# A change to a kernel

A Trainium2 kernel in Tile for eight cores. Each change is traced through the code before it is run; then its result is given, and at the end why.

## The kernel

This version passes the check below. Parts that the changes do not touch are left out, as marked.

~~~python
import numpy as np
import ml_dtypes
import concourse.bass as bass
import concourse.tile as tile
from concourse import mybir
from concourse.libnrt import ArmIdentity
from concourse.replica_groups import get_dma_mask_from_physical
BF = mybir.dt.bfloat16
F32 = mybir.dt.float32
I32 = mybir.dt.int32
AX = mybir.AxisListType
ALU = mybir.AluOpType
ACTF = mybir.ActivationFunctionType
ALL = ("core_a", "core_b", "hbm")
NTOK, C, HD, NH = 2304, 768, 64, 12
G = [list(range(8))]
LAM = 0.01
def input_shard_spec():
    return {
        "L1_conv_w1": (None, ALL, None, None),
        "L1_conv_b1": (None, ALL, None),
        "L1_conv_w2": (None, ALL, None, None),
        "L1_conv_b2": (None, ALL, None),
    }
def _bf(a):
    return np.ascontiguousarray(np.asarray(a, dtype=np.float64).astype(np.float32)).astype(ml_dtypes.bfloat16)
VBASE = [0, 13, 26, 40]
def _variant(c):
    return min(c // 5, 3)
def _constants():
    out = {}
    out["ident"] = _bf(np.eye(128))
    out["anti"] = _bf(np.eye(95)[::-1])
    k = np.arange(NTOK)
    kh, kw = k // 48, k % 48
    oh = np.zeros((63, NTOK))
    oh[62] = 1.0
    oh[kw, k] = 1.0
    base = np.array([VBASE[_variant(c)] for c in k // 128])
    oh[48 + kh - base, k] = 1.0
    out["onehot"] = _bf(oh)
    s = 1.0 / np.sqrt(48.0)
    w = np.arange(48)
    f = np.arange(25)
    fw = np.exp(-2j * np.pi * np.outer(w, f) / 48) * s
    m = np.zeros((2, 48, 25, 2, 2))
    for h2 in range(2):
        m[h2, :, :, 0, h2] = fw.real
        m[h2, :, :, 1, h2] = fw.imag
    out["dftw"] = _bf(m.reshape(96, 100))
    h = np.array([6 * R + 2 * mm + h2 for mm in range(3) for R in range(8) for h2 in range(2)])
    kh_ = np.arange(48)
    fh = np.exp(-2j * np.pi * np.outer(h, kh_) / 48) * s
    a = np.zeros((2, 48, 2, 2, 48))
    b = np.zeros_like(a)
    for q in range(2):
        a[q, :, 0, q, :] = fh.real
        a[q, :, 1, q, :] = fh.imag
        b[q, :, 0, q, :] = -fh.imag
        b[q, :, 1, q, :] = fh.real
    out["dfth_a"] = _bf(a.reshape(96, 192))
    out["dfth_b"] = _bf(b.reshape(96, 192))
    gh = np.conj(fh).T
    gh = gh.reshape(48, 24, 2)
    a = np.zeros((2, 48, 24, 2, 2, 2))
    b = np.zeros_like(a)
    for q in range(2):
        a[q, :, :, q, 0, :] = gh.real
        a[q, :, :, q, 1, :] = gh.imag
        b[q, :, :, q, 0, :] = -gh.imag
        b[q, :, :, q, 1, :] = gh.real
    out["idfth_a"] = _bf(a.reshape(96, 192))
    out["idfth_b"] = _bf(b.reshape(96, 192))
    al = np.full(25, 2.0)
    al[0] = al[24] = 1.0
    ang = 2 * np.pi * np.outer(f, w) / 48
    gr = al[:, None] * np.cos(ang) * s
    gi = -al[:, None] * np.sin(ang) * s
    gi[0] = 0
    gi[24] = 0
    m = np.zeros((25, 2, 2, 2, 48))
    for h2 in range(2):
        m[:, 0, h2, h2, :] = gr
        m[:, 1, h2, h2, :] = gi
    out["idftw"] = _bf(m.reshape(100, 96))
    return out
def kernel(tc, ins, outs):
    nc = tc.nc
    from contextlib import ExitStack
    with ExitStack() as es:
        _body(es, tc, nc, ins, outs[0])
def _body(es, tc, nc, ins, out):
    pid = nc.partition_id()
# ... lines 94 to 98 left out
    cp = es.enter_context(tc.tile_pool(name="const", bufs=1))
    ps1_pool = tc.tile_pool(name="ps1", bufs=8, space=bass.MemoryType.PSUM)
    ps1 = ps1_pool.__enter__()
    def one(name):
        return ps1.tile([128, 512], F32, tag="one", name=name)
    def load_const(k, eng=nc.gpsimd):
        h = consts[k]
        t = cp.tile(list(h.shape), BF, name="s_" + k)
        eng.dma_start(out=t[:], in_=h[:, :])
        return t
    x = ins["x"][0].rearrange("h w c -> (h w) c")
    wq = ins["L0_conv_qkv_w"].rearrange("(c p) (t h d) -> p c t h d", p=128, t=3, h=NH)
    qb = ins["L0_conv_qkv_b"].rearrange("(t h d o) -> d t h o", t=3, h=NH, o=1)
    xp = es.enter_context(tc.tile_pool(name="xch", bufs=1))
    wpool = es.enter_context(tc.tile_pool(name="wta", bufs=1))
    attn_pool = tc.tile_pool(name="attn", bufs=1, side="right")
    ap = attn_pool.__enter__()
    early_pool = tc.tile_pool(name="early", bufs=1, side="right")
    ep = early_pool.__enter__()
    NB, BT = 6, 384
    SQC = float(np.sqrt(C))
    xT = ep.tile([128, 6, NTOK], BF, name="xT")
    wraw = ep.tile([128, 6, 6, 64], BF, name="wraw")
    g1 = cp.tile([128, 6], BF, name="g1")
    nc.gpsimd.dma_start(out=g1[:], in_=ins["L0_conv_ln1_g"].rearrange("(c p) -> p c", p=128))
    g1f = cp.tile([128, 6], F32, name="g1f")
    def load_x(b):
        nc.sync.dma_start_transpose(out=xT[:, :, b * BT:(b + 1) * BT], in_=x[b * BT:(b + 1) * BT, :])
    def load_w(j):
        t, hd = [(0, hA), (0, hB), (1, hA), (1, hB), (2, hA), (2, hB)][j]
        nc.sync.dma_start(out=wraw[:, :, j, :], in_=wq[:, :, t, bass.ds(hd, 1), :].squeeze(2))
# ... lines 130 to 142 left out
    b1n = cp.tile([128, 6], BF, name="b1n")
    nc.sync.dma_start(out=b1n[:], in_=ins["L0_conv_ln1_b"].rearrange("(c p) -> p c", p=128))
    relp = ep.tile([95, 2, 64], BF, name="relp")
# ... lines 146 to 149 left out
    qvb = cp.tile([128, 3, 1], BF, name="qvb")
# ... lines 151 to 154 left out
    KA = ap.tile([128, NTOK], BF, name="KA")
    KB = ap.tile([128, NTOK], BF, name="KB")
    for K in (KA, KB):
        nc.sync.dma_start(out=K[64:127, :], in_=consts["onehot"][:, :])
    eps = cp.tile([128, 1], F32, name="eps")
    nc.gpsimd.memset(eps[:], 1e-5)
    nc.gpsimd.tensor_copy(out=g1f[:], in_=g1[:])
    ones = cp.tile([128, 512], BF, name="ones")
# ... lines 163 to 166 left out
    wg = ep.tile([128, 6 * 384], BF, tag="wgq", name="wg")[:].rearrange("p (c n) -> p c n", c=6)
    wc = ep.tile([128, 6, 385], BF, name="wc")
    nc.gpsimd.memset(wc[:, :, 384:385], 1.0)
    wr2 = wraw[:].rearrange("p c a d -> p c (a d)")
    def prep(j):
        js = slice(j * 128, (j + 1) * 128)
        if j < 2:
            for c in range(6):
                nc.scalar.activation(wg[:, c, js], wr2[:, c, js], ACTF.Copy, scale=g1f[:, c:c + 1])
            return
        return nc.vector.tensor_tensor(out=wg[:, :, js], in0=wr2[:, :, js],
                                in1=g1[:].unsqueeze(2).broadcast_to([128, 6, 128]), op=ALU.mult)
    def center(j):
        js = slice(j * 128, (j + 1) * 128)
        pw = one("pw")
        for c in range(6):
            nc.tensor.matmul(pw[:, 0:128], lhsT=ones[:, 0:128], rhs=wg[:, c, js], start=(c == 0), stop=(c == 5))
        wmean = ep.tile([128, 128], F32, name="wmean", bufs=2)
        nc.vector.tensor_scalar(out=wmean[:], in0=pw[:, 0:128], scalar1=-SQC / C, scalar2=None, op0=ALU.mult)
        return nc.vector.scalar_tensor_tensor(out=wc[:, :, js], in0=wg[:, :, js], scalar=SQC,
                                       in1=wmean[:].unsqueeze(1).broadcast_to([128, 6, 128]),
                                       op0=ALU.mult, op1=ALU.add)
    QA = [ap.tile([128, NTOK], BF, name=f"QA{v}") for v in range(4)]
    QB = [ap.tile([128, NTOK // 2], BF, name=f"QB{v}") for v in range(4)]
    for Q in QA:
        nc.vector.memset(Q[96:128, :], 0.0)
    for Q in QB:
        nc.gpsimd.memset(Q[96:128, :], 0.0)
    qraw = ep.tile([128, NTOK], BF, tag="wgq", name="qraw")
    rB = ep.tile([128, NTOK], F32, name="rB")
    V = ap.tile([128, 18, 2, 65], BF, name="V")
    nc.gpsimd.memset(V[:, :, :, 64:65], 1.0)
    def bsl(b):
        return slice(b * BT, (b + 1) * BT)
    rstds, pqs, sqrts = {}, {}, {}
    def square(b):
        sq = ep.tile([128, 6, BT], BF, name="sq", bufs=2)
        nc.scalar.activation(sq[:, 0:3, :], xT[:, 0:3, bsl(b)], ACTF.Square)
        nc.vector.tensor_tensor(out=sq[:, 3:6, :], in0=xT[:, 3:6, bsl(b)], in1=xT[:, 3:6, bsl(b)], op=ALU.mult)
        return sq
    def vpass(b, sq):
        pv = one("pv")
        pv3 = pv[:, 0:390].rearrange("p (t n) -> p t n", t=3)
        for t in range(3):
            ts = slice(b * BT + t * 128, b * BT + (t + 1) * 128)
            for c in range(6):
                nc.tensor.matmul(pv3[:, t, 0:129], lhsT=xT[:, c, ts], rhs=wc[:, c, 256:385],
                                 start=(c == 0), stop=(c == 5))
        for t in range(3):
            for c in range(6):
                nc.tensor.matmul(pv3[:, t, 129:130], lhsT=sq[:, c, t * 128:(t + 1) * 128], rhs=ones[:, 0:1],
                                 start=(c == 0), stop=(c == 5))
        st = ep.tile([128, 2, 3], F32, name="st", bufs=3)
        nc.vector.tensor_copy(out=st[:], in_=pv3[:, :, 128:130].rearrange("p t s -> p s t"))
        msq = ep.tile([128, 3], F32, name="msq", bufs=3)
        nc.vector.scalar_tensor_tensor(out=msq[:], in0=st[:, 0, :], scalar=-1.0 / C, in1=st[:, 0, :],
                                       op0=ALU.mult, op1=ALU.mult)
        nc.vector.tensor_tensor(out=msq[:], in0=msq[:], in1=st[:, 1, :], op=ALU.add)
        nc.vector.tensor_scalar(out=msq[:], in0=msq[:], scalar1=0.0, scalar2=C * 1e-5, op0=ALU.max, op1=ALU.add)
        std = ep.tile([128, 3], F32, name="std", bufs=3)
        sqrts[b] = nc.scalar.activation(std[:], msq[:], ACTF.Sqrt)
        rstd = ep.tile([128, 3], F32, name="rstd", bufs=3)
        nc.vector.reciprocal(out=rstd[:], in_=std[:])
        rhi = ep.tile([128, 3], BF, name="rhi", bufs=3)
        nc.vector.tensor_copy(out=rhi[:], in_=rstd[:])
        for t in range(3):
            nc.scalar.activation(V[:, b * 3 + t, :, 0:64], pv3[:, t, 0:128].rearrange("p (s d) -> p s d", s=2),
                                 ACTF.Copy, scale=rstd[:, t:t + 1])
        rstds[b] = rhi
    def qmm(b):
        pq = one("pq")
        for c in range(6):
            nc.tensor.matmul(pq[:, 0:BT], lhsT=wc[:, c, 0:128], rhs=xT[:, c, bsl(b)], start=(c == 0), stop=(c == 5))
        pqs[b] = pq
    def qevac(b):
        pr = one("pr")
        for t in range(3):
            nc.tensor.matmul(pr[:, t * 128:(t + 1) * 128], lhsT=rstds[b][:, t:t + 1].broadcast_to([128, 128]), rhs=ident[:], start=True, stop=True)
        nc.scalar.copy(rB[:, bsl(b)], pr[:, 0:BT])
        nc.vector.tensor_tensor(out=qraw[:, bsl(b)], in0=pqs[b][:, 0:BT], in1=rB[:, bsl(b)], op=ALU.mult)
    warm = cp.tile([1, 1], F32, name="warm")
    def qbias(b0, b1):
        bs = slice(b0 * BT, b1 * BT)
        nc.vector.tensor_scalar(out=QA[0][0:64, bs], in0=qraw[0:64, bs], scalar1=bias[0:64, 0:1], scalar2=None, op0=ALU.add)
        nc.vector.tensor_scalar(out=qraw[64:128, bs], in0=qraw[64:128, bs], scalar1=bias[64:128, 0:1], scalar2=None, op0=ALU.add)
    def kpass(b, bank=one):
        pk = bank("pk")
        for c in range(6):
            nc.tensor.matmul(pk[:, 0:BT], lhsT=wc[:, c, 128:256], rhs=xT[:, c, bsl(b)], start=(c == 0), stop=(c == 5))
        for s, K in enumerate((KA, KB)):
            hs = slice(s * 64, (s + 1) * 64)
            nc.vector.scalar_tensor_tensor(out=K[0:64, bsl(b)], in0=pk[hs, 0:BT], scalar=0.125,
                                           in1=rB[hs, bsl(b)], op0=ALU.mult, op1=ALU.mult)
    relT = cp.tile([64, 2, 95], BF, name="relT")
    relB = cp.tile([64, 71], BF, name="relB")
    bias = cp.tile([128, 3], F32, name="bias")
    sqs = {0: square(0)}
    prep(2)
    wcv = center(2)
    for b in range(NB):
        if b + 1 < NB:
            with tc.issue_after(wcv.ins):
                sqs[b + 1] = square(b + 1)
        vpass(b, sqs.pop(b))
        if b == 0:
            with tc.issue_after(wcv.ins):
                prep(0)
                center(0)
                prep(1)
                center(1)
        else:
            qmm(b - 1)
            qevac(b - 1)
        if b >= 3:
            qbias(0 if b == 3 else b - 1, b)
        if b >= 2:
            kpass(b - 2)
        if b == 2:
            pb = one("pb")
            for c in range(6):
                nc.tensor.matmul(pb[:, 0:1], lhsT=wr2[:, c, 0:128], rhs=b1n[:, c:c + 1], start=(c == 0), stop=(c == 5))
            for j in (1, 2):
                for c in range(6):
                    nc.tensor.matmul(pb[0:64, j:j + 1], lhsT=wraw[:, c, 3 + j, :], rhs=b1n[:, c:c + 1],
                                     start=(c == 0), stop=(c == 5))
            nc.vector.tensor_tensor(out=bias[:, 0:1], in0=pb[:, 0:1], in1=qvb[:, 0, :], op=ALU.add)
            nc.vector.tensor_tensor(out=bias[0:64, 1:3], in0=pb[0:64, 1:3], in1=qvb[0:64, 1:3, 0], op=ALU.add)
            prel = one("prel")
            for j in range(2):
                nc.tensor.matmul(prel[0:64, j * 128:j * 128 + 95], lhsT=relp[:, j, :], rhs=anti[:], start=True, stop=True)
            nc.vector.tensor_copy(out=relT[:], in_=prel[0:64, 0:256].rearrange("p (a b) -> p a b", a=2)[:, :, 0:95])
            nc.sync.dma_start(out=relB[:], in_=relT[:, 0, bass.ds(24 - half * 24, 71)])
    with tc.issue_after(sqrts[NB - 1].ins):
        nc.scalar.activation(warm[:], eps[0:1], ACTF.Exp)
    qmm(NB - 1)
    qevac(NB - 1)
    qbias(NB - 1, NB)
    nc.sync.dma_start(out=QB[0][0:64, :], in_=qraw[64:128, bass.ds(half * (NTOK // 2), NTOK // 2)])
    moves = {}
    def rel_units(s, Q, nh, bank):
        q3 = Q[0][0:64, :].rearrange("p (h w) -> p h w", w=48)
        rw3 = Q[0][64:112, :].rearrange("p (h w) -> p w h", w=48)
        relh = ap.tile([48, nh, 48], BF, name=f"relh{s}")
        nu = nh // 8
        wn = 48 // nu
        def rows(i):
            pr = bank()
            for k in range(max(8, wn)):
                if k < 8:
                    hh = i * 8 + k
                    tab = relT[:, 0, 47 - hh:95 - hh] if s == 0 else relB[:, 23 - hh:71 - hh]
                    nc.tensor.matmul(pr[0:48, k * 48:(k + 1) * 48], lhsT=tab, rhs=q3[:, hh, :], start=True, stop=True)
                if k < wn:
                    w = i * wn + k
                    nc.tensor.matmul(pr[64:112, k * nh:(k + 1) * nh],
                                     lhsT=relT[:, 1, 47 - w:95 - w], rhs=q3[:, :, w], start=True, stop=True)
            eng = nc.scalar.copy if s == 0 else nc.vector.tensor_copy
            eng(relh[:, i * 8:(i + 1) * 8, :].rearrange("p b w -> p (b w)"), pr[0:48, 0:384])
            nc.vector.tensor_copy(out=rw3[:, i * wn:(i + 1) * wn, :], in_=pr[64:112, 0:384].rearrange("p (b h) -> p b h", b=wn))
        def move_h():
            for v in range(4):
                n = 14 if v < 3 else 8
                moves[s] = nc.sync.dma_start(out=Q[v][112:112 + n, :],
                                             in_=relh[VBASE[v]:VBASE[v] + n].rearrange("p h w -> p (h w)"))
        def variants():
            nc.vector.tensor_copy(out=Q[1][0:112, :], in_=Q[0][0:112, :])
            nc.vector.tensor_copy(out=Q[2][0:112, :], in_=Q[0][0:112, :])
            if s == 0:
                nc.gpsimd.tensor_copy(out=Q[3][0:112, :], in_=Q[0][0:112, :])
            else:
                nc.vector.tensor_copy(out=Q[3][0:112, :], in_=Q[0][0:112, :])
        units = [lambda i=i: rows(i) for i in range(nu)]
        units.append(lambda: (move_h(), variants()))
        return units
    rel_a = rel_units(0, QA, 48, lambda: one("pr"))
    kpass(3)
    for u in rel_a:
        u()
    kpass(4)
    kpass(5)
    ps1_pool.__exit__(None, None, None)
    wp = wpool.tile([128, 4, 768], BF, name="wp")
    wpB = wpool.tile([128, 2, 768], BF, name="wpB")
    wpr = ins["L0_conv_proj_w"]
    for i in range(4):
        nc.sync.dma_start(out=wp[:, i, :], in_=wpr[i * 192:i * 192 + 128, :])
        nc.sync.dma_start(out=wpB[(i % 2) * 64:(i % 2 + 1) * 64, i // 2, :], in_=wpr[i * 192 + 128:(i + 1) * 192, :])
    xo = wpool.tile([97, 3, 768], BF, name="xo")
    identb = cp.tile([97, 96], BF, name="identb")
    nc.gpsimd.memset(identb[96:97, :], 1.0)
    nc.gpsimd.tensor_copy(out=identb[0:96, :], in_=ident[0:96, 0:96])
    for m in range(3):
        nc.sync.dma_start(out=xo[96:97, m, :], in_=ins["L0_conv_proj_b"][:].unsqueeze(0))
        nc.sync.dma_start(out=xo[0:96, m, :], in_=x[bass.ds(pid * 288 + m * 96, 96), :])
    pbr = wpool.tile([96, 768], BF, name="pbr")
    nc.sync.dma_start(out=pbr[:], in_=ins["L0_conv_mlp_b2"][:].unsqueeze(0).broadcast_to([96, 768]))
    g2 = cp.tile([128, 6], BF, name="g2")
    nc.sync.dma_start(out=g2[:], in_=ins["L0_conv_ln2_g"].rearrange("(c p) -> p c", p=128))
    b2n = cp.tile([128, 6], BF, name="b2n")
    nc.sync.dma_start(out=b2n[:], in_=ins["L0_conv_ln2_b"].rearrange("(c p) -> p c", p=128))
    g2f = cp.tile([128, 6], F32, name="g2f")
    nc.gpsimd.tensor_copy(out=g2f[:], in_=g2[:])
    b2f = cp.tile([128, 6], F32, name="b2f")
    nc.gpsimd.tensor_copy(out=b2f[:], in_=b2n[:])
    bm1 = cp.tile([128, 24], BF, name="bm1")
    nc.sync.dma_start(out=bm1[:], in_=ins["L0_conv_mlp_b1"].rearrange("(c p) -> p c", p=128))
    bm1f = cp.tile([128, 24], F32, name="bm1f")
    nc.gpsimd.tensor_copy(out=bm1f[:], in_=bm1[:])
    w2 = wpool.tile([128, 24, 768], BF, name="w2")
# ... lines 376 to 382 left out
    f1 = cp.tile([96, 2, 96], BF, name="f1")
    nc.sync.dma_start(out=f1[:], in_=ins["L1_conv_w1"][:, 0].rearrange("r i o -> i r o"))
    f1n = cp.tile([96, 2, 96], BF, name="f1n")
    nc.gpsimd.tensor_scalar(out=f1n[:, 0, :], in0=f1[:, 1, :], scalar1=-1.0, scalar2=None, op0=ALU.mult)
    nc.gpsimd.tensor_copy(out=f1n[:, 1, :], in_=f1[:, 0, :])
    f2 = cp.tile([97, 2, 96], BF, name="f2")
    nc.sync.dma_start(out=f2[0:96], in_=ins["L1_conv_w2"][:, 0].rearrange("r i o -> i r o"))
    nc.sync.dma_start(out=f2[96:97], in_=ins["L1_conv_b2"][:, 0, :].unsqueeze(0))
    f2n = cp.tile([96, 2, 96], BF, name="f2n")
    nc.gpsimd.tensor_scalar(out=f2n[:, 0, :], in0=f2[0:96, 1, :], scalar1=-1.0, scalar2=None, op0=ALU.mult)
    nc.gpsimd.tensor_copy(out=f2n[:, 1, :], in_=f2[0:96, 0, :])
    fb1 = cp.tile([96, 2, 1], BF, name="fb1")
    for r in range(2):
        nc.sync.dma_start(out=fb1[:, r, :], in_=ins["L1_conv_b1"][r, 0, :].unsqueeze(1))
    fb1f = cp.tile([96, 2], F32, name="fb1f")
    nc.gpsimd.tensor_copy(out=fb1f[:], in_=fb1[:, :, 0])
    OTA = xp.tile([64, 8, 288], BF, name="OTA")
    OTB = xp.tile([64, 8, 288], BF, name="OTB")
    nc.gpsimd.memset(OTB[:], 0.0)
    OA = xp.tile([128, 8, 288], BF, name="OA")
    OB = xp.tile([128, 10, 288], BF, name="OB")
    x1 = xp.tile([96, 3, 2, 384], F32, name="x1")
    ps2_pool = tc.tile_pool(name="ps2", bufs=1, space=bass.MemoryType.PSUM, reuse_waits="tile")
    ps2 = ps2_pool.__enter__()
    def a2a(src, *dsts):
        with tc.collective(replica_groups=G, shared_outs=list(dsts), sems=1) as cc:
            (recv,) = cc.sems
            inc = 0
            for dst in dsts:
                inc += cc.remote_dma_broadcast_einops(dst, src, remote_sem=recv, rearrange="R p S f -> S p R f")
            cc.wait_inc(recv, inc, acquire=list(dsts))
    NG = 9
# ... lines 415 to 417 left out
    def misc(name):
        return ps2.tile([128, 512], F32, tag="misc", name=name)
    def acc(name):
        return ps2.tile([128, 512], F32, tag="acc", name=name)
    def scores(s, qb_, g):
        K, Q = slots[s][0:2]
        pS = ps2.tile([128, 2, 512], F32, tag="big", bufs=3, name="pS")
        for j in range(2):
            c = 2 * g + j
            nc.tensor.matmul(pS[:, j, 0:384], lhsT=K[0:127, c * 128:(c + 1) * 128],
                             rhs=Q[_variant(c)][0:127, qb_ * 384:(qb_ + 1) * 384], start=True, stop=True)
        P = ap.tile([128, 2, 384], BF, name="P", bufs=7)
        nc.scalar.activation(P[:], pS[:, :, 0:384], ACTF.Exp)
        return P
    def weigh(s, qb_, c, P):
        if c == 0:
            accs[s, qb_] = acc("pacc")
        pa3 = accs[s, qb_][:, 0:195].rearrange("p (t n) -> p t n", t=3)
        for t in range(3):
            nc.tensor.matmul(pa3[:, t, :], lhsT=P[:, t * 128:(t + 1) * 128], rhs=V[:, c, s, :],
                             start=(c == 0 and t == 0), stop=(c == 17 and t == 2))
    def values(s, qb_, g, P):
        for j in range(2):
            weigh(s, qb_, 2 * g + j, P[:, j])
    Os = {}
    def normalize(s, qb_):
        pa3 = accs.pop((s, qb_))[:, 0:195].rearrange("p (t n) -> p t n", t=3)
        rec = ap.tile([128, 3], F32, name="rec", bufs=2)
        nc.vector.reciprocal(out=rec[:], in_=pa3[:, :, 64])
        O = ap.tile([128, 3, 64], BF, name="O", bufs=2)
        nc.vector.tensor_tensor(out=O[:], in0=pa3[:, :, 0:64], in1=rec[:].unsqueeze(2).broadcast_to([128, 3, 64]),
                                op=ALU.mult)
        Os[s, qb_] = O
    def transpose(s, qb_, q0=None):
        OT = slots[s][3]
        off = qb_ * 384 if q0 is None else q0
        O = Os.pop((s, qb_))
        pT = misc("pT")
        for t in range(3):
            nc.tensor.matmul(pT[0:64, t * 128:(t + 1) * 128], lhsT=O[:, t, :], rhs=ident[:], start=True, stop=True)
        nc.vector.tensor_scalar(out=OT[:].rearrange("p s t -> p (s t)")[:, bass.ds(off + s * half * (NTOK // 2), 384)],
                                in0=pT[0:64, 0:384], scalar1=bias[0:64, 1 + s:2 + s], scalar2=None, op0=ALU.add)
    gstate = {}
    nrm = cp.tile([128, 2, 4], BF, name="nrm")
    nc.gpsimd.memset(nrm[:], 0.0)
    flags = [cp.tile([1, 1], I32, name=f"flag{s}") for s in range(2)]
    def guard_units(s):
        K, Q, nblk, _ = slots[s]
        gsq = {}
        def squares(key, src, n):
            gsq[key] = sq = gstate["gp"].tile([64, NTOK], BF, name="gsq", bufs=2)
            nc.gpsimd.tensor_tensor(out=sq[:, 0:n * 128], in0=src[0:64, :], in1=src[0:64, :], op=ALU.mult)
        def norms(key, n, col):
            sq = gsq[key]
            pn = misc("pn")
            for t in range(n):
                nc.tensor.matmul(pn[:, t:t + 1], lhsT=sq[:, t * 128:(t + 1) * 128], rhs=ones[0:64, 0:1],
                                 start=True, stop=True)
            nc.vector.tensor_reduce(out=nrm[:, s, col:col + 1], in_=pn[:, 0:n], axis=AX.X, op=ALU.max)
        def start():
            squares("q", Q[0], nblk * 3)
            squares("k", K, 18)
            gsq["r"] = gstate["gp"].tile([64, 2, 95], BF, name="grel")
            nc.gpsimd.tensor_tensor(out=gsq["r"][:], in0=relT[:], in1=relT[:], op=ALU.mult)
        def rel_norms():
            pn = misc("pn")
            for r in range(2):
                nc.tensor.matmul(pn[0:95, r:r + 1], lhsT=gsq["r"][:, r, :], rhs=ones[0:64, 0:1], start=True, stop=True)
            nc.vector.tensor_copy(out=nrm[0:95, s, 2:4], in_=pn[0:95, 0:2])
        def decide():
            pn = misc("pn")
            for j in range(4):
                nc.tensor.matmul(pn[0:1, j * 128:(j + 1) * 128], lhsT=nrm[:, s, j:j + 1], rhs=ident[:],
                                 start=True, stop=True)
            gp = gstate["gp"]
            m4 = gp.tile([1, 4], F32, name="m4")
            nc.vector.tensor_reduce(out=m4[:], in_=pn[0:1, :].rearrange("p (a b) -> p a b", a=4), axis=AX.X, op=ALU.max)
            b1 = gp.tile([1, 1], F32, name="b1")
            nc.vector.tensor_reduce(out=b1[:], in_=m4[:, 1:4], axis=AX.X, op=ALU.add)
            nc.vector.tensor_scalar(out=b1[:], in0=b1[:], scalar1=m4[:, 0:1], scalar2=3.1, op0=ALU.mult, op1=ALU.mult)
            nc.vector.tensor_scalar(out=b1[:], in0=b1[:], scalar1=4096.0, scalar2=None, op0=ALU.is_le)
            nc.vector.tensor_scalar(out=flags[s][:], in0=b1[:], scalar1=-1.0, scalar2=1.0, op0=ALU.mult, op1=ALU.add)
        return start, [lambda: norms("q", nblk * 3, 0), lambda: norms("k", 18, 1), rel_norms, decide]
    def with_true_max(s):
        K, Q, nblk, _ = slots[s]
        gp = gstate["gp"]
        with tc.For_i(0, nblk * 384, 384) as q0:
            pm = acc("pm")
            for t in range(3):
                mx = gp.tile([128, 7], F32, name="mx")
# ... lines 508 to 515 left out
                nm = gp.tile([128, 1], BF, name="nm")
                nc.vector.tensor_reduce(out=nm[:], in_=mx[:], axis=AX.X, op=ALU.max, negate=True)
                nc.tensor.matmul(pm[0:1, t * 128:(t + 1) * 128], lhsT=nm[:], rhs=ident[:], start=True, stop=True)
            row = gp.tile([1, 384], BF, name="nmrow")
# ... lines 520 to 522 left out
            for c in range(18):
# ... lines 524 to 526 left out
                P = gp.tile([128, 384], BF, name="Pg")
# ... lines 528 to 531 left out
    def guard(s):
        flag = nc.values_load(flags[s][0:1, 0:1], min_val=0, max_val=1)
        with tc.If(flag != 0, preferred_fallthrough_block=False):
            with_true_max(s)
    def late_setup():
        early_pool.__exit__(None, None, None)
        gstate["gp_pool"] = tc.tile_pool(name="guard", bufs=1, side="right")
        gstate["gp"] = gstate["gp_pool"].__enter__()
        gstate["wb_pool"] = tc.tile_pool(name="wtb", bufs=1)
        gstate["w1"] = w1 = gstate["wb_pool"].__enter__().tile([128, 6, 3072], BF, name="w1")
        w1v = ins["L0_conv_mlp_w1"].rearrange("(c p) n -> p c n", p=128)
        with tc.issue_after(moves[0].ins):
            for c in range(6):
                nc.sync.dma_start(out=w1[:, c, :], in_=w1v[:, c, :])
            for c in range(6):
                nc.sync.dma_start(out=w2[:, c * 4:(c + 1) * 4, :], in_=w2v[:, c * 4:(c + 1) * 4, :])
    pps = {}
    def proj_a(m, n):
        if n == 0:
            pps[m] = ps2.tile([128, 2, 512], F32, tag="big", bufs=3, name="pp")
        for k in range(4):
            nc.tensor.matmul(pps[m][0:96, n, 0:384], lhsT=OA[:, 2 * k, m * 96:(m + 1) * 96],
                             rhs=wp[:, k, n * 384:(n + 1) * 384], start=(k == 0), stop=False)
    NS = len(steps)
    late_setup()
    rb = rel_units(1, QB, 24, lambda: misc("pr"))
    (ga0, ga), (gb0, gb) = guard_units(0), guard_units(1)
    units = [ga0] + rb[0:1] + ga + rb[1:] + [gb0] + gb
    halves = [(m, n) for m in range(3) for n in range(2)]
    todo = list(range(NS))
    done = None
    i = 0
    while todo or done:
        if i < NS:
            Ps[i] = scores(*steps[i])
        if done and (i >= done[2] + 2 or i > NS):
            s, qb_, _ = done
            transpose(s, qb_)
            if qb_ == slots[s][2] - 1:
                guard(s)
                if s == 0:
                    a2a(OTA[:], OA[0:64])
                    nc.sync.dma_start(out=OA[64:128, 0:8:2, :], in_=OA[0:64, 1:8:2, :])
            done = None
        for _ in range(2):
            if todo and todo[0] <= i - 3 and not done:
                j = todo.pop(0)
                values(*steps[j], Ps.pop(j))
                if steps[j][2] == NG - 1:
                    normalize(*steps[j][0:2])
                    done = (*steps[j][0:2], i)
        if i >= NS and todo or done and i > NS:
            proj_a(*halves.pop(0))
        if i >= 5 and i % 3 == 2 and units:
            units.pop(0)()
        i += 1
    assert not units
    a2a(OTB[:], OB[0:64, 2:10, :], OB[64:128, 0:8, :])
    for mn in halves:
        proj_a(*mn)
    for m in range(3):
        for n in range(2):
            nc.tensor.matmul(pps[m][0:96, n, 0:384], lhsT=identb[:], rhs=xo[:, m, n * 384:(n + 1) * 384],
                             start=False, stop=False)
    def keep_warm(n, bank):
        pw_ = bank("pwarm")
        for _ in range(n):
            nc.tensor.matmul(pw_[:], lhsT=ones[:, 0:128], rhs=ones[:], start=True, stop=True)
    keep_warm(8, misc)
    qh = pid // 4
    for m in range(3):
        for n in range(2):
            for k in range(2):
                proj_b = nc.tensor.matmul(pps[m][0:96, n, 0:384], lhsT=OB[:, bass.ds(2 + 4 * k + qh, 1), m * 96:(m + 1) * 96].squeeze(1),
                                          rhs=wpB[:, k, n * 384:(n + 1) * 384], start=False, stop=(k == 1))
    with tc.issue_after(proj_b.ins):
        keep_warm(10, misc)
    w1, wb_pool = gstate["w1"], gstate["wb_pool"]
    gstate["gp_pool"].__exit__(None, None, None)
    attn_pool.__exit__(None, None, None)
    sp_ = es.enter_context(tc.tile_pool(name="spec", bufs=1, side="right"))
    mlp_pool = tc.tile_pool(name="mlp", bufs=1, side="right")
    mp = mlp_pool.__enter__()
    xnT = mp.tile([128, 6, 288], BF, name="xnT")
    xns = {}
    def ln_stats(m):
        st = mp.tile([96, 2, 6], F32, name="st", bufs=3)
        for n in range(2):
            nc.vector.bn_stats(out=st[:, n, :], in_=pps[m][0:96, n, 0:384])
        mv = mp.tile([96, 2], F32, name="mv", bufs=3)
        nc.vector.bn_aggr(out=mv[:], in_=st[:].rearrange("p a b -> p (a b)"))
        sd = mp.tile([96, 1], F32, name="sd", bufs=3)
        nc.scalar.activation(sd[:], mv[:, 1:2], ACTF.Sqrt, bias=eps[0:96])
        rs = mp.tile([96, 1], F32, name="rs", bufs=3)
        nc.vector.reciprocal(out=rs[:], in_=sd[:])
        nmr = mp.tile([96, 1], F32, name="nmr", bufs=3)
        last = nc.vector.scalar_tensor_tensor(out=nmr[:], in0=mv[:, 0:1], scalar=-1.0, in1=rs[:], op0=ALU.mult, op1=ALU.mult)
        xn = mp.tile([96, 768], BF, name="xn", bufs=3)
        nc.scalar.activation(xn[:].rearrange("p (a b) -> p a b", a=2), pps[m][0:96, :, 0:384], ACTF.Identity, bias=nmr[:], scale=rs[:])
        xns[m] = xn
        return last
    def residual(m):
        nc.vector.tensor_tensor(out=x1[:, m], in0=pps[m][0:96, :, 0:384],
                                in1=pbr[:].rearrange("p (a b) -> p a b", a=2), op=ALU.add)
    def ln_apply(c):
        for m in range(3):
            nc.tensor.matmul(pts[c][:, m * 96:(m + 1) * 96], lhsT=xns[m][:, c * 128:(c + 1) * 128],
                             rhs=ident[0:96, 0:96], start=True, stop=True)
        if c % 2:
            nc.vector.tensor_scalar(out=xnT[:, c, :], in0=pts[c][:, 0:288], scalar1=g2f[:, c:c + 1],
                                    scalar2=b2f[:, c:c + 1], op0=ALU.mult, op1=ALU.add)
        else:
            nc.scalar.activation(xnT[:, c, :], pts[c][:, 0:288], ACTF.Identity, bias=b2f[:, c:c + 1],
                                 scale=g2f[:, c:c + 1])
    hT = mp.tile([128, 24, 288], BF, name="hT")
    def mlp1(k):
        ph = heads.pop(k) if k in heads else one("ph")
        for c in range(6):
            nc.tensor.matmul(ph[:, 0:288], lhsT=w1[:, c, k * 128:(k + 1) * 128], rhs=xnT[:, c, :],
                             start=(c == 0), stop=(c == 5))
        nc.scalar.activation(hT[:, k, :], ph[:, 0:288], ACTF.Gelu, bias=bm1f[:, k:k + 1])
    ln_stats(0)
    after = ln_stats(1)
    with tc.issue_after(after.ins):
        residual(0)
    after = ln_stats(2)
    with tc.issue_after(after.ins):
        residual(1)
        residual(2)
    ps2_pool.__exit__(None, None, None)
    ps3 = es.enter_context(tc.tile_pool(name="ps3", bufs=1, space=bass.MemoryType.PSUM, reuse_waits="tile"))
    turn = [0]
    def bank(k):
        return ps3.tile([128, 512], F32, tag=f"b{k}", name=f"b{k}")
    def one(name):
        turn[0] = (turn[0] + 1) % 8
        return bank(turn[0])
    pts = {c: bank(c - 2) for c in range(2, 6)}
    heads = {6: bank(4), 7: bank(5)}
    pts[0], pts[1] = bank(6), bank(7)
    for c in range(6):
        ln_apply(c)
    turn[0] = 5
    for k in range(24):
        if k == 6:
            turn[0] = 5
        mlp1(k)
    wb_pool.__exit__(None, None, None)
    fp = es.enter_context(tc.tile_pool(name="fin", bufs=1))
    YG = fp.tile([96, 8, 24, 96], BF, name="YG")
    U = sp_.tile([96, 3, 8, 100], BF, name="U")
    x2s, uss = {}, {}
    def wdft(m, n, s0=0, s1=4):
        pf = one("pf")
        for s in range(s0, s1):
            nc.tensor.matmul(pf[0:96, s * 100:(s + 1) * 100], lhsT=x2s[m][:, n, s * 96:(s + 1) * 96],
                             rhs=dftw[:], start=True, stop=True)
        eng = nc.vector.tensor_copy if n == 0 or s0 else nc.scalar.copy
        eng(uss[m][:, n * 4 + s0:n * 4 + s1, :].rearrange("p s f -> p (s f)"), pf[0:96, s0 * 100:s1 * 100])
        if n == 1 and s1 == 4:
            a2a(uss[m][:], U[:, m])
    pts, yTs = {}, {}
    def to_rows(m, c):
        n, j = c // 3, c % 3
        if j == 0:
            pts[m, n] = one("pt2")
        nc.tensor.matmul(pts[m, n][0:96, j * 128:(j + 1) * 128], lhsT=yTs.pop((m, c))[:], rhs=ident[:],
                         start=True, stop=True)
        last = (m, n) == (2, 1)
        if last or j == 2:
            js = slice(j * 128 if last else 0, (j + 1) * 128)
            nc.vector.tensor_tensor(out=x2s[m][:, n, js], in0=pts[m, n][0:96, js], in1=x1[:, m, n, js], op=ALU.add)
    trail = []
    for m in range(3):
        ms = slice(m * 96, (m + 1) * 96)
        x2s[m] = mp.tile([96, 2, 384], BF, name="x2", bufs=2)
        uss[m] = mp.tile([96, 8, 100], BF, name="us", bufs=3)
        for c in range(6):
# ... lines 710 to 717 left out
            yTs[m, c] = yT = mp.tile([128, 96], BF, name="yT", bufs=3)
# ... lines 719 to 728 left out
    yop = es.enter_context(tc.tile_pool(name="yo", bufs=1, side="right"))
    YO = yop.tile([96, 24, 8, 96], BF, name="YO")
    keep_warm(10, one)
    Ut = sp_.tile([96, 2, 25, 48], BF, name="Ut")
# ... lines 733 to 738 left out
    A = sp_.tile([96, 13, 192], BF, name="A")
    O1 = sp_.tile([97, 13, 2, 96], BF, name="O1")
    nc.gpsimd.memset(O1[96:97], 1.0)
    D = sp_.tile([96, 13, 2, 96], BF, name="D")
    Vs = sp_.tile([96, 24, 100], BF, name="Vs")
    Vs5 = Vs[:].rearrange("p a (k x) -> p a k x", k=25)
    Uv5 = U[:].rearrange("p m r (k x) -> p (m r) k x", k=25)
    nlam = cp.tile([128, 1], F32, name="nlam")
# ... lines 747 to 749 left out
    def dims(q):
        return 2 * q, (2 if q < 6 else 1), (96 if q < 6 else 48)
    def sp_m1(q):
        g0, n, rr = dims(q)
        pA = one("pA")
        for i in range(n):
            g = g0 + i
            for r in range(2):
                lhsT = Ut[:, r, 2 * g:min(2 * g + 2, 25), :].rearrange("p k h -> p (k h)")
                nc.tensor.matmul(pA[0:rr, i * 192:(i + 1) * 192], lhsT=lhsT, rhs=f1nv if r else f1v,
                                 start=(r == 0), stop=(r == 1))
        nc.scalar.copy(A[0:rr, g0:g0 + n, :].rearrange("p b o -> p (b o)"), pA[0:rr, 0:192 * n])
# ... lines 762 to 776 left out
    def sp_m2(q):
# ... lines 778 to 786 left out
        cl = sp_.tile([96, 384], F32, name="cl", bufs=2)
# ... lines 788 to 791 left out
        else:
            sp = sp_.tile([96, 2, 384], BF, name="sp", bufs=2)
# ... lines 794 to 809 left out
    LAG = (0, 2, 4, 6)
# ... lines 811 to 814 left out
    E = sp_.tile([100, 24, 96], BF, name="E")
    Y = sp_.tile([96, 24, 96], BF, name="Y")
    def to_freq_rows(b):
        pE = one("pE")
        for i in range(4):
            nc.tensor.matmul(pE[0:100, i * 96:(i + 1) * 96], lhsT=Vs[:, b * 4 + i, :],
                             rhs=ident[0:96, 0:96], start=True, stop=True)
        (nc.scalar.copy if b % 2 else nc.vector.tensor_copy)(
            E[:, b * 4:(b + 1) * 4, :].rearrange("p b f -> p (b f)"), pE[0:100, 0:384])
    def to_tokens(b):
        pY = one("pY")
        nc.tensor.matmul(pY[0:96, 0:384], lhsT=idftw[:],
                         rhs=E[:, b * 4:(b + 1) * 4, :].rearrange("p a f -> p (a f)"), start=True, stop=True)
        nc.scalar.copy(Y[:, b * 4:(b + 1) * 4, :].rearrange("p b f -> p (b f)"), pY[0:96, 0:384])
        nc.vector.tensor_copy(out=YO[:, b * 4:(b + 1) * 4, 0, :], in_=Y[:, b * 4:(b + 1) * 4, :])
    to_freq_rows(0)
# ... lines 831 to 835 left out
    chips = {ArmIdentity(k, n=128).logical: ArmIdentity(k, n=128).pa for k in range(128)}
    with tc.collective(replica_groups=G, shared_outs=[YG[:]], sems=6) as cc:
        for arm in tc.SwitchCoreId([mybir.EngineType.Pool], n=128):
            rank = arm.logical % 8
            if rank:
                to = chips[arm.logical - rank]
                mask = get_dma_mask_from_physical(arm.pa.phys, to.phys)
                for b in range(6):
                    bs = slice(b * 4, (b + 1) * 4)
                    cc.remote_dma(YG[:, rank, bs, :].rearrange("p a f -> p (a f)"),
                                  Y[:, bs, :].rearrange("p a f -> p (a f)"), remote_sem=cc.sems[b],
                                  pid=to.pnc, routing_id=to.rid, dma_engine_mask=mask)
            else:
                cc.wait_entry_barrier(synchronizes=[])
                for b in range(6):
# ... lines 851 to 853 left out
    with tc.If(pid == 0):
        for b in range(6):
            bs = slice(b * 4, (b + 1) * 4)
            nc.vector.tensor_copy(out=YO[:, bs, 1:8, :], in_=YG[:, 1:8, bs, :].rearrange("p r a f -> p a r f"))
            nc.sync.dma_start(out=outv[:, b // 2, (b % 2) * 4:(b % 2 + 1) * 4, :],
                              in_=YO[:, bs].rearrange("p a r f -> p a (r f)"))
~~~

## The check

Each version is built for the chip and then run in the instruction-level simulator with its race detector on. The run must end, and the outputs must be finite and agree with the reference within bounds. A version can fail by a data race, a semaphore race, a deadlock, NaN or inf, wrong values, a read of memory that it has not written, or a refusal by the build. The simulator fills memory that was never written with NaN and refuses most reads of bytes that still belong to an earlier tile. Tile gives a tile its slot at its first write; tiles of one tag take their slots in the order in which the code first writes them, while other ready work may be reordered; a deadlock over slots is found when the kernel is built.

## Change 1, to the kernel above

~~~diff
--- before.py
+++ after.py
@@ -97,10 +97,12 @@
     hB = (pida // 2) * 3 + 2
     consts = {k: nc.inline_tensor(v, name="c_" + k) for k, v in _constants().items()}
     cp = es.enter_context(tc.tile_pool(name="const", bufs=1))
-    ps1_pool = tc.tile_pool(name="ps1", bufs=8, space=bass.MemoryType.PSUM)
+    ps1_pool = tc.tile_pool(name="ps1", bufs=1, space=bass.MemoryType.PSUM)
     ps1 = ps1_pool.__enter__()
+    turn = [7]
     def one(name):
-        return ps1.tile([128, 512], F32, tag="one", name=name)
+        turn[0] = (turn[0] + 1) % 8
+        return ps1.tile([128, 512], F32, tag=f"b{turn[0]}", name=name)
     def load_const(k, eng=nc.gpsimd):
         h = consts[k]
         t = cp.tile(list(h.shape), BF, name="s_" + k)
@@ -260,6 +262,32 @@
     relT = cp.tile([64, 2, 95], BF, name="relT")
     relB = cp.tile([64, 71], BF, name="relB")
     bias = cp.tile([128, 3], F32, name="bias")
+    moves = {}
+    q3 = QA[0][0:64, :].rearrange("p (h w) -> p h w", w=48)
+    rw3 = QA[0][64:112, :].rearrange("p (h w) -> p w h", w=48)
+    relh = ap.tile([48, 48, 48], BF, name="relh0")
+    def rows_h(b):
+        pr = one("pr")
+        for k in range(8):
+            hh = b * 8 + k
+            nc.tensor.matmul(pr[0:48, k * 48:(k + 1) * 48], lhsT=relT[:, 0, 47 - hh:95 - hh], rhs=q3[:, hh, :],
+                             start=True, stop=True)
+        nc.scalar.copy(relh[:, b * 8:(b + 1) * 8, :].rearrange("p b w -> p (b w)"), pr[0:48, 0:384])
+    def rows_w(i):
+        pr = one("pr")
+        for k in range(8):
+            for e, p0 in ((0, 0), (1, 64)):
+                w = i * 16 + e * 8 + k
+                nc.tensor.matmul(pr[p0:p0 + 48, k * 48:(k + 1) * 48], lhsT=relT[:, 1, 47 - w:95 - w],
+                                 rhs=q3[:, :, w], start=True, stop=True)
+        for e, p0, eng in ((0, 0, nc.scalar.copy), (1, 64, nc.vector.tensor_copy)):
+            w0 = i * 16 + e * 8
+            eng(rw3[:, w0:w0 + 8, :], pr[p0:p0 + 48, 0:384].rearrange("p (b h) -> p b h", b=8))
+    def move_h(h0, h1):
+        for v in range(4):
+            n = 14 if v < 3 else 8
+            moves[0] = nc.sync.dma_start(out=QA[v][112:112 + n, h0 * 48:h1 * 48],
+                                         in_=relh[VBASE[v]:VBASE[v] + n, h0:h1].rearrange("p h w -> p (h w)"))
     sqs = {0: square(0)}
     prep(2)
     wcv = center(2)
@@ -268,19 +296,15 @@
             with tc.issue_after(wcv.ins):
                 sqs[b + 1] = square(b + 1)
         vpass(b, sqs.pop(b))
-        if b == 0:
+        if b == 1:
             with tc.issue_after(wcv.ins):
                 prep(0)
                 center(0)
                 prep(1)
                 center(1)
-        else:
+        if b >= 1:
             qmm(b - 1)
             qevac(b - 1)
-        if b >= 3:
-            qbias(0 if b == 3 else b - 1, b)
-        if b >= 2:
-            kpass(b - 2)
         if b == 2:
             pb = one("pb")
             for c in range(6):
@@ -296,55 +320,59 @@
                 nc.tensor.matmul(prel[0:64, j * 128:j * 128 + 95], lhsT=relp[:, j, :], rhs=anti[:], start=True, stop=True)
             nc.vector.tensor_copy(out=relT[:], in_=prel[0:64, 0:256].rearrange("p (a b) -> p a b", a=2)[:, :, 0:95])
             nc.sync.dma_start(out=relB[:], in_=relT[:, 0, bass.ds(24 - half * 24, 71)])
+        if b >= 2:
+            qbias(0 if b == 2 else b - 1, b)
+            kpass(b - 2)
+        if b == 3:
+            rows_h(0)
+            rows_h(1)
+        if b >= 3:
+            rows_h(b - 1)
     with tc.issue_after(sqrts[NB - 1].ins):
         nc.scalar.activation(warm[:], eps[0:1], ACTF.Exp)
+    move_h(0, 40)
     qmm(NB - 1)
     qevac(NB - 1)
     qbias(NB - 1, NB)
     nc.sync.dma_start(out=QB[0][0:64, :], in_=qraw[64:128, bass.ds(half * (NTOK // 2), NTOK // 2)])
-    moves = {}
-    def rel_units(s, Q, nh, bank):
-        q3 = Q[0][0:64, :].rearrange("p (h w) -> p h w", w=48)
-        rw3 = Q[0][64:112, :].rearrange("p (h w) -> p w h", w=48)
-        relh = ap.tile([48, nh, 48], BF, name=f"relh{s}")
-        nu = nh // 8
-        wn = 48 // nu
+    turn[0] = 0
+    kpass(3)
+    rows_h(NB - 1)
+    for i in range(3):
+        rows_w(i)
+    move_h(40, 48)
+    for v in range(1, 4):
+        nc.vector.tensor_copy(out=QA[v][0:112, 0:384], in_=QA[0][0:112, 0:384])
+    kpass(4)
+    kpass(5)
+    for v in range(1, 4):
+        eng = nc.gpsimd if v == 3 else nc.vector
+        eng.tensor_copy(out=QA[v][0:112, 384:NTOK], in_=QA[0][0:112, 384:NTOK])
+    ps1_pool.__exit__(None, None, None)
+    def rel_units(bank):
+        q3 = QB[0][0:64, :].rearrange("p (h w) -> p h w", w=48)
+        rw3 = QB[0][64:112, :].rearrange("p (h w) -> p w h", w=48)
+        relh = ap.tile([48, 24, 48], BF, name="relh1")
         def rows(i):
             pr = bank()
-            for k in range(max(8, wn)):
+            for k in range(16):
                 if k < 8:
                     hh = i * 8 + k
-                    tab = relT[:, 0, 47 - hh:95 - hh] if s == 0 else relB[:, 23 - hh:71 - hh]
-                    nc.tensor.matmul(pr[0:48, k * 48:(k + 1) * 48], lhsT=tab, rhs=q3[:, hh, :], start=True, stop=True)
-                if k < wn:
-                    w = i * wn + k
-                    nc.tensor.matmul(pr[64:112, k * nh:(k + 1) * nh],
-                                     lhsT=relT[:, 1, 47 - w:95 - w], rhs=q3[:, :, w], start=True, stop=True)
-            eng = nc.scalar.copy if s == 0 else nc.vector.tensor_copy
-            eng(relh[:, i * 8:(i + 1) * 8, :].rearrange("p b w -> p (b w)"), pr[0:48, 0:384])
-            nc.vector.tensor_copy(out=rw3[:, i * wn:(i + 1) * wn, :], in_=pr[64:112, 0:384].rearrange("p (b h) -> p b h", b=wn))
-        def move_h():
+                    nc.tensor.matmul(pr[0:48, k * 48:(k + 1) * 48], lhsT=relB[:, 23 - hh:71 - hh], rhs=q3[:, hh, :],
+                                     start=True, stop=True)
+                w = i * 16 + k
+                nc.tensor.matmul(pr[64:112, k * 24:(k + 1) * 24],
+                                 lhsT=relT[:, 1, 47 - w:95 - w], rhs=q3[:, :, w], start=True, stop=True)
+            nc.vector.tensor_copy(out=relh[:, i * 8:(i + 1) * 8, :].rearrange("p b w -> p (b w)"), in_=pr[0:48, 0:384])
+            nc.vector.tensor_copy(out=rw3[:, i * 16:(i + 1) * 16, :], in_=pr[64:112, 0:384].rearrange("p (b h) -> p b h", b=16))
+        def finish():
             for v in range(4):
                 n = 14 if v < 3 else 8
-                moves[s] = nc.sync.dma_start(out=Q[v][112:112 + n, :],
-                                             in_=relh[VBASE[v]:VBASE[v] + n].rearrange("p h w -> p (h w)"))
-        def variants():
-            nc.vector.tensor_copy(out=Q[1][0:112, :], in_=Q[0][0:112, :])
-            nc.vector.tensor_copy(out=Q[2][0:112, :], in_=Q[0][0:112, :])
-            if s == 0:
-                nc.gpsimd.tensor_copy(out=Q[3][0:112, :], in_=Q[0][0:112, :])
-            else:
-                nc.vector.tensor_copy(out=Q[3][0:112, :], in_=Q[0][0:112, :])
-        units = [lambda i=i: rows(i) for i in range(nu)]
-        units.append(lambda: (move_h(), variants()))
-        return units
-    rel_a = rel_units(0, QA, 48, lambda: one("pr"))
-    kpass(3)
-    for u in rel_a:
-        u()
-    kpass(4)
-    kpass(5)
-    ps1_pool.__exit__(None, None, None)
+                nc.sync.dma_start(out=QB[v][112:112 + n, :],
+                                  in_=relh[VBASE[v]:VBASE[v] + n].rearrange("p h w -> p (h w)"))
+                if v:
+                    nc.vector.tensor_copy(out=QB[v][0:112, :], in_=QB[0][0:112, :])
+        return [lambda i=i: rows(i) for i in range(3)] + [finish]
     wp = wpool.tile([128, 4, 768], BF, name="wp")
     wpB = wpool.tile([128, 2, 768], BF, name="wpB")
     wpr = ins["L0_conv_proj_w"]
@@ -554,7 +582,7 @@
                              rhs=wp[:, k, n * 384:(n + 1) * 384], start=(k == 0), stop=False)
     NS = len(steps)
     late_setup()
-    rb = rel_units(1, QB, 24, lambda: misc("pr"))
+    rb = rel_units(lambda: misc("pr"))
     (ga0, ga), (gb0, gb) = guard_units(0), guard_units(1)
     units = [ga0] + rb[0:1] + ga + rb[1:] + [gb0] + gb
     halves = [(m, n) for m in range(3) for n in range(2)]
@@ -580,7 +608,7 @@
                 if steps[j][2] == NG - 1:
                     normalize(*steps[j][0:2])
                     done = (*steps[j][0:2], i)
-        if i >= NS and todo or done and i > NS:
+        if i == NS or done and i > NS:
             proj_a(*halves.pop(0))
         if i >= 5 and i % 3 == 2 and units:
             units.pop(0)()
@@ -597,7 +625,6 @@
         pw_ = bank("pwarm")
         for _ in range(n):
             nc.tensor.matmul(pw_[:], lhsT=ones[:, 0:128], rhs=ones[:], start=True, stop=True)
-    keep_warm(8, misc)
     qh = pid // 4
     for m in range(3):
         for n in range(2):
@@ -614,10 +641,11 @@
     mp = mlp_pool.__enter__()
     xnT = mp.tile([128, 6, 288], BF, name="xnT")
     xns = {}
-    def ln_stats(m):
+    def ln_stats(m, pins=()):
         st = mp.tile([96, 2, 6], F32, name="st", bufs=3)
         for n in range(2):
-            nc.vector.bn_stats(out=st[:, n, :], in_=pps[m][0:96, n, 0:384])
+            with pinned(pins[n] if pins else None):
+                nc.vector.bn_stats(out=st[:, n, :], in_=pps[m][0:96, n, 0:384])
         mv = mp.tile([96, 2], F32, name="mv", bufs=3)
         nc.vector.bn_aggr(out=mv[:], in_=st[:].rearrange("p a b -> p (a b)"))
         sd = mp.tile([96, 1], F32, name="sd", bufs=3)
@@ -626,56 +654,71 @@
         nc.vector.reciprocal(out=rs[:], in_=sd[:])
         nmr = mp.tile([96, 1], F32, name="nmr", bufs=3)
         last = nc.vector.scalar_tensor_tensor(out=nmr[:], in0=mv[:, 0:1], scalar=-1.0, in1=rs[:], op0=ALU.mult, op1=ALU.mult)
-        xn = mp.tile([96, 768], BF, name="xn", bufs=3)
-        nc.scalar.activation(xn[:].rearrange("p (a b) -> p a b", a=2), pps[m][0:96, :, 0:384], ACTF.Identity, bias=nmr[:], scale=rs[:])
-        xns[m] = xn
+        xns[m] = (mp.tile([96, 2, 384], BF, name="xn", bufs=3), rs, nmr)
         return last
+    def pinned(op):
+        from contextlib import nullcontext
+        return tc.issue_after(op.ins) if op else nullcontext()
+    def ln_norm(m, n, eng):
+        xn, rs, nmr = xns[m]
+        if eng == 0:
+            return nc.scalar.activation(xn[:, n], pps[m][0:96, n, 0:384], ACTF.Identity, bias=nmr[:], scale=rs[:])
+        return nc.vector.tensor_scalar(out=xn[:, n], in0=pps[m][0:96, n, 0:384], scalar1=rs[:], scalar2=nmr[:],
+                                       op0=ALU.mult, op1=ALU.add)
     def residual(m):
         nc.vector.tensor_tensor(out=x1[:, m], in0=pps[m][0:96, :, 0:384],
                                 in1=pbr[:].rearrange("p (a b) -> p a b", a=2), op=ALU.add)
     def ln_apply(c):
         for m in range(3):
-            nc.tensor.matmul(pts[c][:, m * 96:(m + 1) * 96], lhsT=xns[m][:, c * 128:(c + 1) * 128],
+            nc.tensor.matmul(pts[c][:, m * 96:(m + 1) * 96], lhsT=xns[m][0][:, c // 3, (c % 3) * 128:(c % 3 + 1) * 128],
                              rhs=ident[0:96, 0:96], start=True, stop=True)
-        if c % 2:
-            nc.vector.tensor_scalar(out=xnT[:, c, :], in0=pts[c][:, 0:288], scalar1=g2f[:, c:c + 1],
+        if c in (3, 5):
+            return nc.vector.tensor_scalar(out=xnT[:, c, :], in0=pts[c][:, 0:288], scalar1=g2f[:, c:c + 1],
                                     scalar2=b2f[:, c:c + 1], op0=ALU.mult, op1=ALU.add)
         else:
-            nc.scalar.activation(xnT[:, c, :], pts[c][:, 0:288], ACTF.Identity, bias=b2f[:, c:c + 1],
+            return nc.scalar.activation(xnT[:, c, :], pts[c][:, 0:288], ACTF.Identity, bias=b2f[:, c:c + 1],
                                  scale=g2f[:, c:c + 1])
     hT = mp.tile([128, 24, 288], BF, name="hT")
-    def mlp1(k):
-        ph = heads.pop(k) if k in heads else one("ph")
+    def mlp1(ks):
+        ph = {k: heads.pop(k) if k in heads else one("ph") for k in ks}
         for c in range(6):
-            nc.tensor.matmul(ph[:, 0:288], lhsT=w1[:, c, k * 128:(k + 1) * 128], rhs=xnT[:, c, :],
-                             start=(c == 0), stop=(c == 5))
-        nc.scalar.activation(hT[:, k, :], ph[:, 0:288], ACTF.Gelu, bias=bm1f[:, k:k + 1])
-    ln_stats(0)
-    after = ln_stats(1)
-    with tc.issue_after(after.ins):
+            for k in ks:
+                nc.tensor.matmul(ph[k][:, 0:288], lhsT=w1[:, c, k * 128:(k + 1) * 128], rhs=xnT[:, c, :],
+                                 start=(c == 0), stop=(c == 5))
+        for k in ks:
+            nc.scalar.activation(hT[:, k, :], ph[k][:, 0:288], ACTF.Gelu, bias=bm1f[:, k:k + 1])
+    nmr0 = ln_stats(0)
+    ln_norm(0, 0, 0)
+    ln_norm(0, 1, 0)
+    nmr1 = ln_stats(1)
+    nmr2 = ln_stats(2, (nmr0, nmr1))
+    ln_norm(1, 0, 0)
+    ln_norm(1, 1, 1)
+    ln_norm(2, 0, 0)
+    op = ln_norm(2, 1, 1)
+    with tc.issue_after(op.ins):
         residual(0)
-    after = ln_stats(2)
-    with tc.issue_after(after.ins):
-        residual(1)
-        residual(2)
     ps2_pool.__exit__(None, None, None)
     ps3 = es.enter_context(tc.tile_pool(name="ps3", bufs=1, space=bass.MemoryType.PSUM, reuse_waits="tile"))
-    turn = [0]
     def bank(k):
         return ps3.tile([128, 512], F32, tag=f"b{k}", name=f"b{k}")
     def one(name):
         turn[0] = (turn[0] + 1) % 8
         return bank(turn[0])
-    pts = {c: bank(c - 2) for c in range(2, 6)}
-    heads = {6: bank(4), 7: bank(5)}
-    pts[0], pts[1] = bank(6), bank(7)
+    heads = {k: bank(j) for k, j in ((0, 0), (1, 1), (4, 2), (5, 3), (6, 4), (7, 5))}
+    pts = {}
     for c in range(6):
-        ln_apply(c)
+        pts[c] = bank(6 + c % 2)
+        last = ln_apply(c)
+    with tc.issue_after(last.ins):
+        residual(1)
+        residual(2)
     turn[0] = 5
-    for k in range(24):
-        if k == 6:
+    mlp1((0, 1))
+    for k in range(2, 24):
+        if k == 8:
             turn[0] = 5
-        mlp1(k)
+        mlp1((k,))
     wb_pool.__exit__(None, None, None)
     fp = es.enter_context(tc.tile_pool(name="fin", bufs=1))
     YG = fp.tile([96, 8, 24, 96], BF, name="YG")
@@ -826,7 +869,6 @@
         nc.tensor.matmul(pY[0:96, 0:384], lhsT=idftw[:],
                          rhs=E[:, b * 4:(b + 1) * 4, :].rearrange("p a f -> p (a f)"), start=True, stop=True)
         nc.scalar.copy(Y[:, b * 4:(b + 1) * 4, :].rearrange("p b f -> p (b f)"), pY[0:96, 0:384])
-        nc.vector.tensor_copy(out=YO[:, b * 4:(b + 1) * 4, 0, :], in_=Y[:, b * 4:(b + 1) * 4, :])
     to_freq_rows(0)
     for b in range(6):
         if b < 5:
@@ -854,6 +896,7 @@
     with tc.If(pid == 0):
         for b in range(6):
             bs = slice(b * 4, (b + 1) * 4)
+            nc.scalar.copy(YO[:, bs, 0, :], Y[:, bs, :])
             nc.vector.tensor_copy(out=YO[:, bs, 1:8, :], in_=YG[:, 1:8, bs, :].rearrange("p r a f -> p a r f"))
             nc.sync.dma_start(out=outv[:, b // 2, (b % 2) * 4:(b % 2 + 1) * 4, :],
                               in_=YO[:, bs].rearrange("p a r f -> p a (r f)"))
~~~

### Trace

1. Hunks in order.
   - ps1 changes from one tag with `bufs=8` to eight tags `b0..b7` with `bufs=1`.
   - `rows_h`, `rows_w` and `move_h` for QA are defined early. `prep`/`center` 0 and 1 move to b == 1. `qbias`/`kpass` move below the bias block.
   - The QA variant copies are split by columns. `rel_units` now serves QB only.
   - The `proj_a` condition changes, and `keep_warm(8, misc)` goes.
   - The LN normalise step is split over ScalarE and VectorE, and `xn` becomes [96, 2, 384].
   - ps3 banks are reassigned, and `residual(1)`, `residual(2)` move after `ps2_pool.__exit__`.
   - The copy of Y into YO moves into `tc.If(pid == 0)`.

2. ps1 slots by hand, from `turn = [7]`.
   - pwarm takes b0, center(2) takes b1; b=0 vpass b2.
   - b=1: vpass b3, center b4 and b5, qmm(0) b6, qevac b7.
   - b=2: vpass b0, qmm b1, qevac b2, pb b3, prel b4, kpass(0) b5.
   - b=3: vpass b6, qmm b7, qevac b0, kpass(1) b1, rows_h(0..2) b2 to b4.
   - b=5: vpass b2, qmm(4) b3, qevac b4, kpass(3) b5, rows_h(4) b6. Then qmm(5) b7, qevac b0.
   - After `turn[0] = 0`: kpass(3) b1, rows_h(5) b2, rows_w b3 to b5, kpass(4) b6, kpass(5) b7.
   
   Does a tile outlive its turn? The longest-lived is pq, read by the qevac right after it. Eight tags of one bank make eight banks, and no tile needs one that comes after its own successor. No cycle arises.

3. Why does kpass(3) run twice? The loop at b=5 already calls `kpass(b - 2)`, and the old text did the same before its explicit `kpass(3)`. The second run rewrites KA and KB with the same values from the same wc, xT and rB, so values hold.

4. Moving prep/center 0 and 1 to b=1: who reads wc[:, :, 0:256] first? vpass reads `wc[:, c, 256:385]`, which comes from center(2) and, for column 384, from the GpSimd memset. qmm(0) follows center(1) within b=1. `wg` and `qraw` share tag `wgq`; qraw's first write is qevac(0), after center(1), the last reader of wg. In order.

5. Is bias written before qbias? At b=2 the pb block writes `bias[:, 0:1]`, and `qbias(0, 2)` now stands below it. `relT` is written in the same block, before rows_h at b=3. rows_h(b) reads q3 rows 8b..8b+7, columns 384b..384b+383. rows_h(0) and (1) follow qbias(0,2), rows_h(2) follows qbias(2,3), rows_h(4) follows qbias(4,5), and rows_h(5) follows qbias(5,6). All are written first.

6. move_h(0, 40) reads relh query rows 0 to 39, produced by rows_h(0..4), all before it in the code. move_h(40, 48) follows rows_h(5). For v=3 the source is partitions 40..47. Destinations are 112..125 at most, columns 0:1920 and 1920:2304, which together cover all 2304. Row 126 keeps the memset zero. `moves[0]` still exists before `late_setup`.

7. rows_w: w = 16i + 8e + k. For i=0, e=0 covers 0..7 and e=1 covers 8..15; i=2 ends at 47. Outputs are pr[0:48] and pr[64:112], 8×48 = 384 columns.
   - Every matmul has `start=True` over its own columns. By the Trainium skill's PSUM page such a flag clears bits, not data, so neighbours survive.
   - ScalarE reads quadrants 0 and 1, VectorE 2 and 3. The PSUM page says different quadrants of one bank do not collide.
   - The ScalarE write goes from partition 0 to 64. kpass already moves 64 to 0 across one instruction on VectorE; for such a shift on ScalarE the Trainium skill does not state a ban, and start 64 with 48 lanes is a plain dim-0 range.
   - The two engines write disjoint w columns of QA[0]; Tile tracks both.

8. The variant copies read QA[0][0:112], columns 0:384, after all three rows_w, then columns 384:2304. Both halves of each QA[v] are written before scores begin. GpSimd copies SBUF to SBUF only, so PSUM is not involved.

9. `rel_units(bank)`: three rows plus finish makes four units, as before (nu=3 plus one), so `rb[0:1]` and `rb[1:]` and `assert not units` stand. In `finish`, QB[v] for v = 1..3 is still copied from QB[0].

10. proj_a by hand. At i = NS the condition holds: half (0,0). At NS+1 there is no done, so nothing. At NS+2 the last value step sets done, and half (0,1) runs. At NS+3 transpose and guard clear done. Two halves are popped and four remain for `for mn in halves`, starting at (1,0), which creates pps[1]. During guard(1) only one `big` slot is held by pp, where the old loop held two. This relieves slots.

11. LN: `tensor_scalar` with rs then nmr gives x·rs + nmr, equal to the activation form. Both scalars are fp32 [96, 1], and only one tensor input is in PSUM. Index: c·128 equals (c // 3)·384 + (c % 3)·128. `pinned` is defined before ln_stats is called; the pins are earlier VectorE instructions, so no cycle.

12. ps3 banks. heads: 0→b0, 1→b1, 4→b2, 5→b3, 6→b4, 7→b5; pts alternate b6, b7. After `turn[0] = 5`, k=2 takes b6, k=3 b7, k=4..7 the heads, then turn is 5 again: k=8 b6, k=9 b7, k=10 b0. First writes per tag run in code order: b6 holds pts 0, 2, 4, k=2, k=8. mlp1((0, 1)) keeps two groups in two different banks, so flags do not clash.

13. The sharp question: `residual(1)` and `residual(2)` read `pps[1]` and `pps[2]` after `ps2_pool.__exit__`. Can a ps3 tile overwrite those bytes first? ps2 has acc and misc (one bank each) and big (3×2 banks). What runs before the residuals writes only b6 and b7. b0 to b5 are first written by mlp1, later in code. Releases depend on all accessors of a tile, generated after tracing, and ps3 uses `reuse_waits="tile"`, so a head in b2 should wait for residual(1).

14. Can that wait form a cycle? residual(1) is queued behind ln_apply(5) on VectorE, which needs b7. If b6 and b7 lie over acc and misc, they become free after pm/pacc, transposes and pwarm, independent of the residuals. Had they lain over the pair of pps[1] or pps[2], pts would wait on the residual and close a cycle. The old assignment put the earliest pts (0 and 1) on b6 and b7 and the latest heads on b4 and b5, which fits big at 0..5. k=0 and 1 on b0 and b1 need pps[0], freed by residual(0). Whether the builder rejects an access after the pool's exit is not shown.

15. YO: `nc.scalar.copy(YO[:, bs, 0, :], Y[:, bs, :])` fills index 0, VectorE fills 1:8, and then the DMA reads all eight. Only core 0 reads YO, and its Y blocks are written outside the If. First writes of tiles inside an If already occur in `with_true_max`. Closed.

16. Weighing: sources, banks and indices line up throughout. The riskiest access is the read of pps[1] and pps[2] after the pool's exit; per-tile release with `reuse_waits="tile"`, and mlp1 standing after the residuals, close it. The remaining doubt is a refusal or a stale-tile read there, then a slot cycle. The forecast is a pass.

Verdict before the run: it passes the check (chance of passing: 66 in 100).

### Result

The version deadlocked.

~~~text
concourse.bass_interp.DeadlockException: Deadlock detected!
Core 0, ins I-2777, BassTilePoolBoundary (release boundary of pool ps2) from kernel.py::701 deadlocked waiting for instruction I-2818, InstTensorTensor from kernel.py::669 to complete in instruction I-2777
Core 0, ins I-2777, BassTilePoolBoundary (release boundary of pool ps2) from kernel.py::701 deadlocked waiting for instruction I-2817, InstTensorTensor from kernel.py::669 to complete in instruction I-2777
Core 0, ins I-2777, BassTilePoolBoundary (release boundary of pool ps2) from kernel.py::701 deadlocked waiting for instruction I-5181, BassTileRelease from test.py::541 to start in instruction I-2777
Core 0, ins I-2777, BassTilePoolBoundary (release boundary of pool ps2) from kernel.py::701 deadlocked waiting for instruction I-5182, BassTileRelease from test.py::541 to start in instruction I-2777
Core 0, ins I-2778, BassTilePoolBoundary (alloc boundary of pool ps3) from kernel.py::702 deadlocked waiting for instruction I-2777, BassTilePoolBoundary (release boundary of pool ps2) from kernel.py::701 to start in instruction I-2778
Core 0, ins I-2788, InstMatmult from kernel.py::673 deadlocked waiting for instruction I-2778, BassTilePoolBoundary (alloc boundary of pool ps3) from kernel.py::702 to complete in instruction I-2788
Core 0, ins I-2789, InstMatmult from kernel.py::673 deadlocked waiting for instruction I-2778, BassTilePoolBoundary (alloc boundary of pool ps3) from kernel.py::702 to complete in instruction I-2789
Core 0, ins I-2789, InstMatmult from kernel.py::673 deadlocked waiting for instruction I-2788, InstMatmult from kernel.py::673 to start in instruction I-2789
Core 0, ins I-2790, InstMatmult from kernels/tile_own_3
~~~

## Trying a fix

The message says I-2777, the release boundary of pool ps2, waits for I-2817 and I-2818, two `InstTensorTensor` at kernel.py::669, which the order of the code makes `residual(1)` and `residual(2)`. I-2778, the alloc boundary of ps3, waits for I-2777, and matmuls I-2788 and I-2789 wait for I-2778. The change placed both residuals under `issue_after(last.ins)`, where `last` is `ln_apply(5)`. That instruction needs matmuls into ps3, so the ring closes at the pool boundary, whichever banks the tiles take. Step 14 looked for the cycle only between banks. The text is cut after I-2789. One repair is to let every reader of `pps` run without ps3. Placing both beside `residual(0)`, behind `op` and before the exit, keeps the new normalise order and the new banks.

~~~diff
--- before.py
+++ after.py
@@ -699,4 +699,6 @@
     with tc.issue_after(op.ins):
         residual(0)
+        residual(1)
+        residual(2)
     ps2_pool.__exit__(None, None, None)
     ps3 = es.enter_context(tc.tile_pool(name="ps3", bufs=1, space=bass.MemoryType.PSUM, reuse_waits="tile"))
@@ -710,8 +712,5 @@
     for c in range(6):
         pts[c] = bank(6 + c % 2)
-        last = ln_apply(c)
-    with tc.issue_after(last.ins):
-        residual(1)
-        residual(2)
+        ln_apply(c)
     turn[0] = 5
     mlp1((0, 1))
~~~

All three residuals now need the projection sums, `pbr`, an earlier VectorE instruction and the earlier ScalarE reads of their `pps` banks, all independent of ps3. The ps2 boundary can therefore complete, then ps3 opens and `ln_apply` proceeds. No tile is added, so bank and SBUF totals stay unchanged. The remaining risk is a fault that the deadlock hid, such as the later bank order or the first writes of `YO` inside the `If`; both look sound in the printed code, so a pass is likely. Chance of passing: 86 in 100.

The patched version passed the check.

The pass confirms that no other fault in the change stopped this check; the patched version was not run on a chip. The patch cures the fault for the check: no `pps` reader follows ps2's exit. It gives up part of the change, the residuals queued behind `ln_apply(5)`: now ps3 opens only after all three. Keeping that order would need the `pts` tiles outside ps3 or the `pps` tiles outside ps2. No run tested the other hunks alone.

## Why change 1 failed

The rule comes from the message: while the build orders the instructions, a pool on the bytes of a released pool opens at one boundary, which waits for the whole release boundary of that pool, so this wait is not bank by bank. An access to ps2 may therefore depend on nothing in ps3. Before the change, all three residuals stood above the exit, pinned only behind `ln_stats` instructions that use no ps3 tile.

On a chip. The build stops while the instructions are being ordered, so no program exists and nothing reaches a chip.

The trace in hindsight. Steps 13 and 14 went wrong. Step 13 assumed that with `reuse_waits="tile"` no boundary stands between the two pools while the build orders the instructions. Step 14 then asked which banks b6 and b7 overlie. Apart from the name of that argument, nothing printed supported overlap of the two pools without a boundary between them. Step 14 had a doubt in the right place, but put it as a refusal of the access after the exit. Step 16 closed the case on the same assumption.

The version before had all three residuals above the exit, where none of them waited for a ps3 tile. The patched version restores that position.

Step 10 holds. Under the old condition halves were popped at NS, NS+1 and NS+2, so two `pps` tiles were held during `guard(1)`, against one in change 1.

To carry over. When a reader of an old pool's tile is moved past that pool's exit, check whether it is ordered after any instruction using the pool opened next; a release boundary that waits for the reader, and an alloc boundary that waits for the release, close a cycle.
